# A change to a kernel

A Trainium2 kernel in raw Bass. Each change is traced through the code before it is run; then its result is given, and at the end why.

## The inputs

From the reference program:

~~~python
kernel_name = 'mk_adaln_d1_jaxref_r2_f5b9ad'
~~~

The reference program's inputs, by name, type and shape:

~~~text
L0_attn_x: float32 [2, 4096, 512]
L0_attn_win_f: float32 [2048, 512]
L0_attn_wconv_f: float32 [1024, 1, 4]
L0_attn_bconv_f: float32 [1024]
L0_attn_wx_f: float32 [64, 1024]
L0_attn_wdt_f: float32 [1024, 32]
L0_attn_bdt_f: float32 [1024]
L0_attn_Alog_f: float32 [1024, 16]
L0_attn_Dp_f: float32 [1024]
L0_attn_wout_f: float32 [512, 1024]
L0_attn_win_b: float32 [2048, 512]
L0_attn_wconv_b: float32 [1024, 1, 4]
L0_attn_bconv_b: float32 [1024]
L0_attn_wx_b: float32 [64, 1024]
L0_attn_wdt_b: float32 [1024, 32]
L0_attn_bdt_b: float32 [1024]
L0_attn_Alog_b: float32 [1024, 16]
L0_attn_Dp_b: float32 [1024]
L0_attn_wout_b: float32 [512, 1024]
L0_attn_wproj: float32 [512, 1024]
L0_attn_bproj: float32 [512]
L0_ffn_weight: float32 [512, 512]
L0_ffn_bias: float32 [512]
L0_c: float32 [2, 512]
L0_wmod: float32 [512, 3072]
~~~

## The kernel

This version passes the check below. Parts that the changes do not touch are left out, as marked.

~~~python
import concourse.bass as bass
from concourse import mybir
from contextlib import ExitStack
ACT = mybir.ActivationFunctionType
ALU = mybir.AluOpType
AX = mybir.AxisListType
EXP_LN = "natural_log_exp_and_others"
SILU = "silu_and_others"
f32 = mybir.dt.float32
u32 = mybir.dt.uint32
f8 = mybir.dt.float8e4
P = 128
D = 512
DI = 1024
N = 16
TAPS = 4
RANK = 32
# ... lines 18 to 20 left out
T = 512
TT = T // P
KD = D // P
MT = DI // P
NQ = N // 2
POS = MT * NQ
CH_DIR = ROWS // T
CHUNKS = 2 * CH_DIR
CH_SEQ = L // T
HALO = TAPS - 1
W_U = T + HALO
BLK = 32
NBLK = D // BLK
# ... lines 34 to 41 left out
NS, NA, NT = len(STRAIGHT), len(ASIDE), len(TURNED)
PLACES = 4
JOINS = {n: min(n // 2 + LATE, NQ - 1) for n in ASIDE}
HC, HR = 4, NA
KEPT_BEHIND = 4
AHEAD = 6
GROUP = 32
NG = P // GROUP
# ... lines 50 to 68 left out
BANK = {name: bank for name, at, bank in SCHEDULE}
BY_END = [name for name, at, bank in sorted(SCHEDULE, key=lambda entry: entry[1][-1])]
NUM = {name: e for e, name in enumerate(BY_END)}
LAST = {}
for e, (name, at, bank) in enumerate(SCHEDULE):
    earlier = [other for other, _, b in SCHEDULE[:e] if b == bank]
    LAST[name] = (earlier[-1], False) if earlier else ([other for other, _, b in SCHEDULE if b == bank][-1], True)
URGENT = [f"Z{j}" for j in range(MT)] + ["U3"]
# ... lines 77 to 79 left out
BY_ACT = [name for name in sorted(AT, key=lambda name: (TAKE[name], name not in URGENT, NUM[name])) if name[0] != "Y"]
EVA = len(BY_ACT)
NUM_ACT = {name: e for e, name in enumerate(BY_ACT)}
GATED = {7: (("Z", 0),), 15: (("Z", 1),), 23: (("Z", 2),), 31: (("C", 0), ("Z", 3)), 39: (("C", 2), ("Z", 4)),
         47: (("C", 4), ("Z", 5)), 53: (("C", 6), ("Z", 6)), 63: (("Z", 7),)}
# ... lines 85 to 92 stand in the diff
RING = 2
NORM_POS = 54
C_SCALE, C_SHIFT, C_KEEP, C_ROWS = 0, KD, 2 * KD, 2 * KD + 1
MODC = C_ROWS + 2 * TT
XR, XS = ROWS // P, ROWS // P // 2
def setup_stage(nc, io, dram):
    with ExitStack() as ctx:
        sb = lambda name, shape, dt=f32: ctx.enter_context(nc.sbuf_tensor(name, shape, dt))
        sem = lambda name: ctx.enter_context(nc.semaphore(name))
        ident = sb("su_ident", [P, P])
# ... lines 103 to 105 left out
        stack = sb("su_stack", [P, GROUP])
        taps, wtap = sb("su_taps", [P, 2, MT * NG]), sb("su_wtap", [P, 2, MT * NG, GROUP])
# ... lines 108 to 113 left out
        modt = sb("su_modt", [P, CHUNKS + 2, MODC])
# ... lines 115 to 120 left out
        loaded, wout_loaded = sem("su_loaded"), [sem("su_wout_loaded0"), sem("su_wout_loaded1")]
# ... lines 122 to 127 left out
        x_loaded, flip_made = [sem(f"su_x_loaded{k}") for k in range(8)], sem("su_flip_made")
# ... lines 129 to 171 left out
        def _(pool):
            pool.memset(ident[:], 0.0).then_inc(ident_made, 1)
            pool.wait_ge(ident_made, 1)
            pool.affine_select(out=ident[:], in_=ident[:], compare_op=ALU.not_equal, fill=1.0, base=0,
                               pattern=[[-1, P]], channel_multiplier=1).then_inc(ident_made, 1)
# ... lines 177 to 179 left out
            pool.affine_select(out=flip[:], in_=flip[:], compare_op=ALU.not_equal, fill=1.0, base=1 - P,
                               pattern=[[1, P]], channel_multiplier=1).then_inc(flip_made, 1)
            pool.memset(stack[:], 0.0).then_inc(stack_made, 1)
            for k in range(TAPS):
                pool.wait_ge(stack_made, k + 1)
                pool.affine_select(out=stack[:], in_=stack[:], compare_op=ALU.not_equal, fill=1.0, base=-k * GROUP,
                                   pattern=[[-1, GROUP]], channel_multiplier=1).then_inc(stack_made, 1)
# ... lines 187 to 241 left out
        def _(dve):
# ... lines 243 to 299 left out
            for lo, n in ((0, CH_DIR), (CHUNKS, 2)):
                nc.vector.tensor_scalar(modt[:, lo:lo + n, C_ROWS:C_ROWS + TT], by_chunk(rstd[:])[:, 0:n], -1.0, None, ALU.mult)
                ins = nc.vector.tensor_tensor(modt[:, lo:lo + n, C_ROWS + TT:MODC], by_chunk(rstd[:])[:, 0:n], mean[:, 0:n],
                                              ALU.mult)
            ins.then_inc(rows_kept, 1)
def scan_stage(nc, io, dram):
    with ExitStack() as ctx:
        sb = lambda name, shape, dt=f32: ctx.enter_context(nc.sbuf_tensor(name, shape, dt))
        ps = lambda name, shape: ctx.enter_context(nc.psum_tensor(name, shape, f32))
        sem = lambda name: ctx.enter_context(nc.semaphore(name))
        ident = sb("ident", [P, P])
        win_u, wtap = sb("win_u", [P, RING, KD, P]), sb("wtap", [P, RING, NG, GROUP])
        win_z, skip = sb("win_z", [P, 2, KD, P]), sb("skip", [P, 2, P])
        wx, wdt, comb = sb("wx", [P, MT, RANK + 2 * N]), sb("wdt", [RANK, DI]), sb("comb", [P, MT, D])
# ... lines 314 to 319 stand in the diff
        hT = sb("hT", [P, 2, KD, T])
        u = sb("u", [P, 2, MT, T])
        z = sb("z", [P, T])
        dbc = sb("dbc", [P, T])
# ... lines 324 to 327 left out
        hC, hR, turned = sb("hC", [P, HC, T]), sb("hR", [P, HR, T]), sb("turned", [P, NT, T])
        CT = sb("CT", [P, 2, TT, N])
# ... lines 330 to 334 left out
        bg = [ps("bg0", [P, T]), ps("bg1", [P, T]), ps("bg2", [P, T])]
        consts_made, cleared = sem("consts_made"), sem("cleared")
        x_loaded, wx_loaded, wdt_loaded = sem("x_loaded"), sem("wx_loaded"), sem("wdt_loaded")
        comb_loaded = [sem("comb_loaded0"), sem("comb_loaded1")]
        bconv_loaded, modt_loaded = sem("bconv_loaded"), sem("modt_loaded")
        A_loaded = [sem("A_loaded0"), sem("A_loaded1")]
        wu_loaded, wt_loaded = ([sem(f"wu_loaded{k}") for k in range(RING)], [sem(f"wt_loaded{k}") for k in range(RING)])
        pre_stored, hist_stored, tapped_loaded = ([sem("pre_stored0"), sem("pre_stored1")], sem("hist_stored"),
                                                  sem("tapped_loaded"))
# ... lines 344 to 347 left out
        bg_ready, bg_free = sem("bg_ready"), sem("bg_free")
        cur_loaded, hist_made = sem("cur_loaded"), sem("hist_made")
        u_made, z_made = sem("u_made"), sem("z_made")
        dl_exp, dl_ln, delta_made, du_made = sem("dl_exp"), sem("dl_ln"), sem("delta_made"), sem("du_made")
        dA_made, dBu_made, h_made = sem("dA_made"), sem("dBu_made"), sem("h_made")
# ... lines 353 to 359 stand in the diff
        freed = lambda i, name: i * EVA + (PRO + NUM_ACT[name] + 1)
        straight = lambda g, n: g * NS + (len([k for k in STRAIGHT if k < n]) + C0)
        aside = lambda g, n: g * NA + len([k for k in ASIDE if k < n])
        side = lambda g, n: g * len(SIDE) + len([k for k in SIDE if k < n])
        ring = lambda g, q: (g * NQ + q) % AHEAD
        KEEPING = [q for q in range(NQ) if 2 * q in STRAIGHT or 2 * q + 1 in STRAIGHT]
        kept = lambda g, q: g * len(KEEPING) + len([k for k in KEEPING if k < q])
# ... lines 367 to 375 stand in the diff
                sp.dma_start(wtap[:, m % RING].rearrange("p j c -> p (j c)"),
# ... lines 377 to 386 stand in the diff
                sp.dma_start(comb[:, half * TT:(half + 1) * TT, :],
                             dram["comb"][d][:, half * TT * D:(half + 1) * TT * D]).then_inc(comb_loaded[half], 16)
            def load_z(d, j):
                sp.dma_start(win_z[:, j % 2].rearrange("p k c -> p (k c)"), io["win"][d, MT + j]).then_inc(wz_loaded[j % 2], 16)
                sp.dma_start(skip[:, j % 2], dram["skip"][d, j]).then_inc(sk_loaded[j % 2], 16)
            def load_steps(d):
                sp.dma_start(wdt[:], io["wdtT"][d]).then_inc(wdt_loaded, 16)
                sp.dma_start(bdt[:], io["bdt"][:, d, :]).then_inc(wdt_loaded, 16)
            def load_BC(s, stored, last, turned, d):
                sp.dma_start(dram["bc"][s], dbc[RANK:RANK + 2 * N, :]).then_inc(dbc_stored, 16)
# ... lines 397 to 414 left out
            def chunk(i, s, rows, row0, d, d1, d2):
                for p in range(POS):
# ... lines 417 to 430 left out
                    if p % NQ == 1 and j > 0:
                        sp.wait_ge(bg_ready, ready(i, f"Y{j - 1}"))
                        load_z(d if j < MT - 1 else d1, (j + 1) % MT)
                    for tt in range(TT):
                        if p == TAKE[f"O{tt}"]:
                            sp.wait_ge(bg_free, freed(i, f"O{tt}"))
                            sp.dma_start(dram["part"][bass.ds(i * KD + tt, 1)].rearrange("a p t -> p (a t)"),
                                         outev[:, tt % 2, :]).then_inc(out_stored[tt % 2], 16)
                    if p == TAKE["O0"]:
                        sp.dma_start(cur[:], dram["modt"][:, 2:, :][:, bass.ds(i, 1), :].rearrange("p a c -> p (a c)")).then_inc(cur_loaded, 16)
                    for m in range(MT):
                        if p == AT[f"C{m}"][-1] + 1:
# ... lines 443 to 449 stand in the diff
                        if p == AT[f"U{m}"][-1] + 1 and m + RING < MT:
                            sp.wait_ge(bg_ready, ready(i, f"U{m}"))
                            load_wu(d1, m + RING)
                        if p == TAKE[f"U{m}"]:
# ... lines 454 to 462 stand in the diff
                        store_hist(s)
                    if p == TAKE["C7"] + 1:
                        sp.wait_ge(bg_free, freed(i, "C7"))
                        sp.dma_start(bconv[:], io["bconv"][:, d2, :]).then_inc(bconv_loaded, 16)
                    if p == TAKE["D7"] + 1:
                        sp.wait_ge(bg_free, freed(i, "D7"))
                        load_steps(d1)
                    if p == AT["X"][-1] + 1:
                        sp.wait_ge(bg_ready, ready(i, "X"))
                        sp.dma_start(wx[:], io["wx"][d2]).then_inc(wx_loaded, 16)
                    if p == POS - 1:
                        sp.wait_ge(bg_free, freed(i, "X"))
# ... lines 475 to 528 stand in the diff
                    chunk(q * 2 + s, s, "x", q * (2 * T) + (2 + s) * T, 0, 0, 0)
            chunk(CH_DIR - 2, 0, "x_reversed", 0, 0, 0, 1)
            chunk(CH_DIR - 1, 1, "x_reversed", T, 0, 1, 1)
            with sp.Fori(0, half) as q:
                for s in range(2):
                    chunk(q * 2 + (CH_DIR + s), s, "x_reversed", q * (2 * T) + (2 + s) * T, 1, 1, 1)
            for s in range(2):
                chunk(CHUNKS - 2 + s, s, "x", 0, 1, 1, 1)
            for tt in range(TT):
                sp.wait_ge(bg_free, EVA * CHUNKS + PRO + tt + 1)
# ... lines 539 to 573 stand in the diff
            pool.memset(z[:], 0.0).then_inc(consts_made, 1)
            for started, count in ((h_made, H0), (hC_made, C0), (hC_used, U0), (hR_used, R0), (state_saved, S0),
                                   (z_made, Z0), (hist_made, 1), (dA_made, DU0)):
                pool.sem_inc(started, count)
            def steps(g, m, s, made):
                pool.wait_ge(dl_ln, g + 1)
                pool.tensor_tensor(delta[:, m % 2, :], sp_a[:], sp_r[:], ALU.add).then_inc(delta_made, 1)
                pool.wait_ge(delta_made, g + 1)
                if m == 0:
                    pool.wait_ge(u_made, made)
                pool.tensor_tensor(du[:, m % 2, :], delta[:, m % 2, :], u[:, s, m, :], ALU.mult).then_inc(du_made, 1)
            steps(0, 0, 0, MT)
            for i in range(CHUNKS):
                s = i % 2
                for j in range(MT):
                    g = i * MT + j
                    pool.wait_ge(du_made, g + 1)
                    for q in range(NQ):
                        p = j * NQ + q
                        pool.wait_ge(h_made, g * N + 2 * (q + 1 - AHEAD) + H0)
                        before, pair = divmod(g * NQ + q - AHEAD, NQ)
# ... lines 595 to 614 left out
                        if q == 6:
                            m, ms = (j + 1, s) if j + 1 < MT else (0, 1 - s)
# ... lines 617 to 620 left out
        def _(act):
            def take_step(made, bank, g, m):
                act.wait_ge(bg_ready, made)
                if g > 0:
                    act.wait_ge(delta_made, g)
                act.activation(sp_r[:], bank[:], ACT.Relu, bias=bdt[:, m:m + 1])
                act.activation(sp_a[:], bank[:], ACT.Abs, bias=bdt[:, m:m + 1]).then_inc(bg_free, 1)
            def step_exp(taken):
                act.wait_ge(bg_free, taken)
                act.activation(sp_a[:], sp_a[:], ACT.Exp, scale=-1.0).then_inc(dl_exp, 1)
            def step_ln(g):
                act.wait_ge(dl_exp, g + 1)
                act.activation(sp_a[:], sp_a[:], ACT.Ln, bias=1.0).then_inc(dl_ln, 1)
            def take_hT(made, bank, k, slot, table):
                act.wait_ge(bg_ready, made)
                act.activation(hT[:, slot, k, :], bank[:], ACT.Identity, scale=table[:, C_SCALE + k:C_SCALE + k + 1],
# ... lines 637 to 647 stand in the diff
                act.wait_ge(bg_ready, made)
                act.activation(u[:, s, m, :], bank[:], ACT.Identity, bias=bconv[:, m:m + 1]).then_inc(bg_free, 1)
            def silu_u(taken, m, count, s):
                act.wait_ge(bg_free, taken)
                both = u[:, s, m:m + count, :].rearrange("p m t -> p (m t)")
                act.activation(both, both, ACT.Silu).then_inc(u_made, count)
            def take_z(made, bank, g):
                act.wait_ge(bg_ready, made)
                act.wait_ge(gated, g + 1)
                act.copy(z[:], bank[:]).then_inc(bg_free, 1)
            def silu_z(taken):
                act.wait_ge(bg_free, taken)
                act.activation(z[:], z[:], ACT.Silu).then_inc(z_made, 1)
            def take_dbc(made, bank):
                act.wait_ge(bg_ready, made)
                act.copy(dbc[0:RANK + 2 * N, :], bank[0:RANK + 2 * N, :]).then_inc(bg_free, 1)
            def take_CT(made, bank, slot):
                act.wait_ge(bg_ready, made)
                rows = bank[:].rearrange("p (t n) -> p t n", t=TT)
                act.copy(CT[:, slot], rows[:, :, RANK + N:RANK + 2 * N]).then_inc(bg_free, 1)
            def take_turned(made, bank, n, s):
                act.wait_ge(bg_ready, made)
                for tt in range(TT):
                    ins = act.mul(turned[:, TURNED.index(n), tt * P:(tt + 1) * P], bank[:, tt * P:(tt + 1) * P],
                                  CT[:, s, tt, n:n + 1])
                ins.then_inc(bg_free, 1)
# ... lines 674 to 691 stand in the diff
                if before in STRAIGHT:
                    act.wait_ge(hC_made, straight(tile, before + 1))
                    if before % 2 == 0 and before + 1 in STRAIGHT:
                        act.wait_ge(state_saved, kept(tile, before // 2 + 1) + S0)
                else:
                    act.wait_ge(h_made, tile * N + before + 1 + H0)
                act.activation(place(n)[:], delta[:, j % 2, :], ACT.Exp,
                               scale=A[:, i % 2, j * N + n:j * N + n + 1]).then_inc(dA_made, 1)
            def keep_state(g, j, n):
                if n in SIDE:
                    act.wait_ge(h_made, g * N + n + 1 + H0)
                    act.copy(state[:, j * N + n:j * N + n + 1], dBu[:, ring(g, n // 2), n % 2, T - 1:T]).then_inc(side_saved, 1)
            def take(name, i, s, g):
                kind, k, made, bank = name[0], int(name[1:] or 0), ready(i, name), bg[BANK[name]]
                if kind == "D":
                    if k == 0:
                        act.wait_ge(wdt_loaded, i * 32 + 64)
                    take_step(made, bank, g + 1, k)
                if kind == "O":
                    if k == 0:
# ... lines 712 to 721 stand in the diff
                    take_dbc(made, bank)
                if kind == "T":
                    take_turned(made, bank, k % N, s)
                if kind == "K":
                    take_CT(made, bank, 1 - s)
                if kind == "H":
# ... lines 728 to 766 stand in the diff
                act.wait_ge(bg_free, freed(i - 1, "K"))
                act.wait_ge(A_loaded[s], i // 2 * 16 + 16)
                for j in range(MT):
                    g = i * MT + j
                    m, ms = (j + 1, s) if j + 1 < MT else (0, 1 - s)
                    act.wait_ge(delta_made, g + 1)
                    for q in range(NQ):
# ... lines 774 to 800 left out
                        for tt in range(TT):
                            if p == NORM_POS + tt:
                                normalize(i + 2, tt, cur)
            take_yT(MT * CHUNKS - 1, EV * (CHUNKS - 1) + PRO + NUM["Y6"] + 1)
            act.wait_ge(gain_loaded, CHUNKS * 16 + 16)
            for tt in range(TT):
                take_out(EV * CHUNKS + PRO + tt + 2, bg[tt % 2], CHUNKS, tt, CHUNKS * 32 + (tt // 2) * 16 + O0)
        @block.tensor
        def _(pe):
            def bank_free(i, name):
                before, earlier = LAST[name]
                c = i - 1 if earlier else i
                if before[0] == "Y":
                    pe.wait_ge(gated, c * MT + (int(before[1:]) + 2 if before != "Y7" else 1))
# ... lines 815 to 826 stand in the diff
                per = len(range(m % RING, MT, RING))
                pe.wait_ge(wu_loaded[m % RING], (c * per + m // RING + 1) * 16)
                if m == 0 and c > 0:
                    pe.wait_ge(bg_free, freed(c - 2, "H3"))
                for k in ks:
                    ins = nc.tensor.matmul(bank[:], win_u[:, m % RING, k, :], hT[:, slot, k, :],
                                           start=(k == 0), stop=(k == KD - 1))
                if ks[-1] == KD - 1:
# ... lines 835 to 849 stand in the diff
                pe.wait_ge(wz_loaded[j % 2], loads)
                for k in ks:
                    ins = nc.tensor.matmul(bank[:], win_z[:, j % 2, k, :], hT[:, slot, k, :],
                                           start=(k == 0), stop=(k == KD - 1))
# ... lines 854 to 862 stand in the diff
                    ins.then_inc(bg_ready, 1)
            def transpose_C(bank):
                for tt in range(TT):
                    ins = nc.tensor.matmul(bank[:, tt * P:(tt + 1) * P], dbc[:, tt * P:(tt + 1) * P], ident[:],
                                           start=True, stop=True, is_transpose=True, skip_group_check=True)
                ins.then_inc(bg_ready, 1)
            def transpose_state(bank, g, n):
                pe.wait_ge(h_made, g * N + n + 1 + H0)
                for tt in range(TT):
                    ins = nc.tensor.matmul(bank[:, tt * P:(tt + 1) * P], dBu[:, ring(g, n // 2), n % 2, tt * P:(tt + 1) * P],
                                           ident[:], start=True, stop=True, is_transpose=True, skip_group_check=True)
                ins.then_inc(bg_ready, 1)
# ... lines 875 to 907 left out
            def background(i, s, p):
                for name, at, own in SCHEDULE:
                    bank, kind, k = bg[own], name[0], int(name[1:] or 0)
                    for piece in range(len(at)):
# ... lines 912 to 928 left out
                        if kind == "X":
                            project_dbc(bank, i + 1, 1 - s, part(MT))
                        if kind == "K":
                            pe.wait_ge(bg_free, freed(i, "X"))
                            transpose_C(bank)
                        if kind == "D":
                            if k == 0:
                                pe.wait_ge(bg_free, freed(i, "X"))
                                pe.wait_ge(wdt_loaded, i * 32 + 64)
                            project_step(bank, k)
                        if kind == "O":
                            project_out(bank, i, k, 1 - s, part(MT))
                        if kind == "H":
# ... lines 942 to 957 stand in the diff
                    pe.wait_ge(bg_free, PRO_NUM["X"] + 1)
                    transpose_C(bank)
                if name == "D0":
                    pe.wait_ge(bg_free, PRO_NUM["X"] + 1)
                    pe.wait_ge(wdt_loaded, 32)
                    project_step(bank, 0)
            pe.wait_ge(bg_free, PRO)
            for i in range(CHUNKS):
                s = i % 2
                for j in range(MT):
                    g = i * MT + j
                    for q in range(NQ):
# ... lines 970 to 976 left out
                        for n in (2 * q, 2 * q + 1):
                            if n in STRAIGHT:
                                pe.wait_ge(hC_made, straight(g, n + 1))
                                add_state(hC[:, (j * NS + STRAIGHT.index(n)) % HC, :], n == 0).then_inc(hC_used, 1)
            pe.wait_ge(bg_free, EVA * CHUNKS + PRO)
            turn_back(bg[OWN_BANK], MT * CHUNKS - 1, MT - 1, 1, 64 * CHUNKS + 16, EVA * CHUNKS + PRO)
            for tt in range(TT):
                if tt >= 2:
                    pe.wait_ge(bg_free, EVA * CHUNKS + PRO + tt - 1)
                project_out(bg[tt % 2], CHUNKS, tt, 1, range(MT))
        @block.vector
        def _(dve):
            def gate(made, bank, g, m, s):
                dve.wait_ge(bg_ready, made)
# ... lines 991 to 997 stand in the diff
                    g = i * MT + j
                    if i % CH_SEQ:
                        dve.wait_ge(side_saved, side(g - MT + 1, 0))
                    for q in range(NQ):
# ... lines 1002 to 1004 left out
                        for k in range(2):
# ... lines 1006 to 1008 left out
                            to = dBu[:, ring(g, q), k, :] if n in SIDE else place(n)[:]
                            nc.vector.tensor_tensor_scan(to, place(n)[:], dBu[:, ring(g, q), k, :],
# ... lines 1011 to 1033 left out
def final_stage(nc, io, dram, out):
    PAIRS = ROWS // (2 * P)
    HALF = PAIRS // NB
    SLOTS = 4
    with ExitStack() as ctx:
        sb = lambda name, shape, dt=f32: ctx.enter_context(nc.sbuf_tensor(name, shape, dt))
        ps = lambda name, shape: ctx.enter_context(nc.psum_tensor(name, shape, f32))
        sem = lambda name: ctx.enter_context(nc.semaphore(name))
        ident = sb("f_ident", [P, P])
# ... lines 1043 to 1052 left out
        scale = sb("f_scale", [P, 2, 4 * NBLK])
# ... lines 1054 to 1059 left out
        per = ps("f_per", [P, 3, 4 * NBLK])
        amax, own, rscale = per[:, 0, :], per[:, 1, :], per[:, 2, :]
        consts_made, small, wmod_loaded, w_in = sem("f_consts"), sem("f_small"), sem("f_wmodl"), sem("f_win")
# ... lines 1063 to 1066 left out
        loaded = [sem(f"f_loaded{k}") for k in range(SLOTS)]
# ... lines 1068 to 1128 left out
        def _(pool):
            pool.memset(ident[:], 0.0).then_inc(consts_made, 1)
            pool.wait_ge(consts_made, 1)
            pool.affine_select(out=ident[:], in_=ident[:], compare_op=ALU.not_equal, fill=1.0, base=0,
                               pattern=[[-1, P]], channel_multiplier=1)
# ... lines 1134 to 1162 left out
        def _(act):
# ... lines 1164 to 1174 left out
            def normalize(r, a):
                act.wait_ge(stats_made, r + 1)
                wait_past(act, nrm_made, r)
                act.activation(rstd[:], mv[:, :, 1], ACT.Ln, bias=eps[:, 0:1]).then_inc(log_made, 1)
                act.wait_ge(log_made, r + 1)
                act.activation(rstd[:], rstd[:], ACT.Exp, scale=-0.5).then_inc(rstd_made, 1)
                act.wait_ge(rstd_made, r + 1)
                act.mul(minus_rstd[:], rstd[:], -1.0).then_inc(negated, 1)
                act.wait_ge(negated, r + 1)
                for t in range(2):
                    ins = act.mul(nb[:, t:t + 1], mv[:, t, 0:1], minus_rstd[:, t:t + 1])
                ins.then_inc(nb_made, 1)
                act.wait_ge(nb_made, r + 1)
                wait_past(act, ratio_made, r - 1)
                for t in range(2):
                    ins = act.activation(nrm[:, a % 2, t, :], x1[:, a % SLOTS, t, :], ACT.Identity, scale=rstd[:, t:t + 1],
                                         bias=nb[:, t:t + 1])
                ins.then_inc(nrm_made, 1)
# ... lines 1193 to 1372 left out
def program(nc, io, out):
    dram = {
        "comb": nc.dram_tensor("comb_scratch", (2, P, MT * D), f32).ap(),
        "wtap": nc.dram_tensor("wtap_scratch", (2, MT, P, NG * GROUP), f32).ap(),
        "pre": nc.dram_tensor("pre_scratch", (2, MT, P, W_U), f32).ap(),
        "skip": nc.dram_tensor("skip_scratch", (2, MT, P, P), f32).ap(),
        "modt": nc.dram_tensor("mod_scratch", (P, CHUNKS + 2, MODC), f32).ap(),
        "gain": nc.dram_tensor("gain_scratch", (P, CHUNKS, 2 * KD), f32).ap(),
        "A": nc.dram_tensor("A_scratch", (P, 2, MT * N), f32).ap(),
        "bc": nc.dram_tensor("bc_scratch", (2, 2 * N, T), f32).ap(),
        "part": nc.dram_tensor("part_scratch", ((CHUNKS + 1) * KD, P, T), f32).ap(),
# ... lines 1384 to 1387 left out
def kernel(**inputs):
# ... lines 1389 to 1393 left out
    columns = lambda w: w.reshape(MT, P, -1).transpose(1, 0, 2)
    layouts = {
        "x": a["L0_attn_x"].reshape(ROWS, D),
        "x_reversed": a["L0_attn_x"].reshape(ROWS, D)[::-1],
        "cT": a["L0_c"].T,
        "wmod": a["L0_wmod"],
        "win": np.stack([w.T.reshape(KD, P, 2 * MT, P).transpose(2, 1, 0, 3).reshape(2 * MT, P, KD * P)
# ... lines 1401 to 1406 stand in the diff
        "bdt": np.stack([columns(w)[:, :, 0] for w in both("bdt")], 1),
        "Alog": np.stack([columns(w).reshape(P, MT * N) for w in both("Alog")], 1),
        "Dp": np.stack([columns(w)[:, :, 0] for w in both("Dp")], 1),
        "wout": np.stack(both("wout")),
# ... lines 1411 to 1413 left out
        "bias": a["L0_ffn_bias"],
    }
    nc = bacc.Bacc("TRN2", target_bir_lowering=False, num_devices=1, dynamic_dma_scratch_size=8192)
    arrays, io = {}, {}
    for name, v in layouts.items():
        arrays[f"in_{name}"] = np.ascontiguousarray(v)
        io[name] = nc.dram_tensor(f"in_{name}", v.shape, mybir.dt.from_np(v.dtype), kind="ExternalInput").ap()
# ... lines 1421 to 1424 left out
~~~

## The check

Each version is built for the chip and then run in the instruction-level simulator with its race detector on. The run must end, and the outputs must be finite and agree with the reference within bounds. A version can fail by a data race, a semaphore race, a deadlock, NaN or inf, wrong values, a read of memory that it has not written, or a refusal by the build. The simulator fills memory that was never written with NaN and refuses most reads of bytes that still belong to an earlier tile.

## Change 1, to the kernel above

~~~diff
--- before.py
+++ after.py
@@ -85,8 +85,7 @@
 assert all(TAKE[f"{kind}{m + (kind == 'C')}"] < p + (kind == "Z") and (kind == "C" or p // NQ == m) for p in GATED for kind, m in GATED[p])
 assert sorted(m for p in GATED for kind, m in GATED[p] if kind == "C") == list(range(0, MT, 2))
 assert sorted(m for p in GATED for kind, m in GATED[p] if kind == "Z") == list(range(MT))
-PROLOGUE = (["H0", "H1", "H2", "H3", "U0", "U1", "U2", "C0", "U3", "C1", "U4", "C2", "U5", "C3", "U6", "C4", "U7", "C5",
-             "C6", "C7", "X", "K", "D0", "H0'", "H1'", "H2'", "H3'"])
+PROLOGUE = ([f"H{k}" for k in range(KD)] + [f"U{m}" for m in range(MT)] + ["X", "D0", "K"] + [f"H{k}'" for k in range(KD)])
 PRO = len(PROLOGUE)
 PRO_NUM = {name: e for e, name in enumerate(PROLOGUE)}
 assert all(LAST[name][0][0] != "Y" for name in LAST if LAST[name][1])
@@ -314,6 +313,7 @@
         bconv, bdt, A = sb("bconv", [P, MT]), sb("bdt", [P, MT]), sb("A", [P, 2, MT * N])
         modt, cur = sb("modt", [P, 2, MODC]), sb("cur", [P, MODC])
         gain = sb("gain", [P, 2 * KD])
+        taps = sb("taps", [P, MT, TAPS])
         xin, tapped = comb[:, 0:TT, :], comb[:, TT:2 * TT, :]
         pre, hist = sb("pre", [P, 2, T]), sb("hist", [P, MT, HALO])
         outev = pre
@@ -353,7 +353,8 @@
         hR_made, hR_used, side_saved = sem("hR_made"), sem("hR_used"), sem("side_saved")
         hC_made, hC_used, state_saved = sem("hC_made"), sem("hC_used"), sem("state_saved")
         yT_taken, gated = sem("yT_taken"), sem("gated")
-        gain_loaded, tapped_too = sem("gain_loaded"), sem("tapped_too")
+        gain_loaded, taps_loaded, conv_added = sem("gain_loaded"), sem("taps_loaded"), sem("conv_added")
+        second_loaded = sem("second_loaded")
         block = ctx.enter_context(nc.Block())
         H0, C0, U0, R0, S0, Z0, O0, DU0 = 2 * AHEAD, HC, HC, HR, 2, 1, 16, 1
         ready = lambda i, name: i * EV + (PRO + NUM[name] + 1)
@@ -367,9 +368,9 @@
         place = lambda n: dA[n % PLACES]
         @block.sync
         def _(sp):
-            def load_x(rows, row0):
+            def load_x(rows, row0, place=xin, there=x_loaded):
                 for tt in range(TT):
-                    sp.dma_start(xin[:, tt, :], io[rows][bass.ds(row0 + tt * P, P), :]).then_inc(x_loaded, 16)
+                    sp.dma_start(place[:, tt, :], io[rows][bass.ds(row0 + tt * P, P), :]).then_inc(there, 16)
             def load_wu(d, m):
                 sp.dma_start(win_u[:, m % RING].rearrange("p k c -> p (k c)"), io["win"][d, m]).then_inc(wu_loaded[m % RING], 16)
             def load_wt(d, m):
@@ -377,10 +378,10 @@
                              dram["wtap"][d, m]).then_inc(wt_loaded[m % RING], 16)
             def store_pre(par, m):
                 sp.dma_start(dram["pre"][par, m][:, HALO:], pre[:, m % 2, :]).then_inc(pre_stored[m % 2], 16)
-            def load_tapped(par, m, place=tapped, there=tapped_loaded):
+            def load_tapped(par, m):
                 rows = dram["pre"][par, m].rearrange("(j c) w -> c j w", c=GROUP)
                 for k in range(TAPS):
-                    sp.dma_start(place[k * GROUP:(k + 1) * GROUP, :, :], rows[:, :, k:k + T]).then_inc(there, 16)
+                    sp.dma_start(tapped[k * GROUP:(k + 1) * GROUP, :, :], rows[:, :, k:k + T]).then_inc(tapped_loaded, 16)
             def store_hist(par):
                 sp.dma_start(dram["pre"][par].rearrange("m p w -> p m w")[:, :, 0:HALO], hist[:]).then_inc(hist_stored, 16)
             def load_comb(d, half):
@@ -443,7 +444,7 @@
                             sp.wait_ge(bg_ready, ready(i, f"C{m}"))
                             if m + 1 < MT:
                                 load_wt(d1, m + 1)
-                                sp.wait_ge(pre_stored[(m + 1) % 2], i * 64 + ((m + 1) // 2) * 16 + 80)
+                                sp.wait_ge(pre_stored[(m + 1) % 2], i * 64 + ((m + 1) // 2) * 16 + 16)
                                 load_tapped(1 - s, m + 1)
                             else:
                                 load_comb(d, 1)
@@ -454,9 +455,9 @@
                             sp.wait_ge(bg_free, freed(i, f"U{m}"))
                             store_pre(1 - s, m)
                             if m == 0:
-                                sp.wait_ge(hist_stored, i * 16 + 48)
+                                sp.wait_ge(hist_stored, i * 16 + 16)
                                 sp.dma_start(A[:, 1 - s], dram["A"][:, d1, :]).then_inc(A_loaded[1 - s], 16)
-                                sp.wait_ge(pre_stored[0], i * 64 + 80)
+                                sp.wait_ge(pre_stored[0], i * 64 + 16)
                                 load_tapped(1 - s, 0)
                     if p == TAKE["U7"] + 1:
                         sp.wait_ge(hist_made, i * MT + 2 * MT + 1)
@@ -475,54 +476,28 @@
                         load_BC(1 - s, i * 16 + 32, i * MT + MT - 1, ready(i, "H3"), d)
             for k in range(2):
                 sp.sem_inc(out_stored[k], O0)
+            sp.dma_start(modt[:], dram["modt"][:, 0:2, :]).then_inc(modt_loaded, 16)
             load_x("x", 0)
-            sp.dma_start(modt[:], dram["modt"][:, 0:2, :]).then_inc(modt_loaded, 16)
+            for m in range(RING):
+                load_wu(0, m)
+            sp.dma_start(taps[:], io["taps"]).then_inc(taps_loaded, 16)
+            load_x("x", T, tapped, second_loaded)
             sp.dma_start(cur[:], dram["modt"][:, 1, :]).then_inc(cur_loaded, 16)
             sp.dma_start(gain[:], dram["gain"][:, 0, :]).then_inc(gain_loaded, 16)
-            for m in range(RING):
-                load_wu(0, m)
-            for m in range(RING):
-                load_wt(0, m)
             sp.dma_start(bconv[:], io["bconv"][:, 0, :]).then_inc(bconv_loaded, 16)
             sp.dma_start(wx[:], io["wx"][0]).then_inc(wx_loaded, 16)
             load_steps(0)
             sp.dma_start(A[:, 0], dram["A"][:, 0, :]).then_inc(A_loaded[0], 16)
             load_z(0, 0)
             sp.dma_start(skip[:, 1], dram["skip"][0, 7]).then_inc(sk_loaded[1], 16)
-            sp.wait_ge(consts_made, 2)
-            for par in range(2):
-                store_hist(par)
-            sp.wait_ge(bg_ready, PRO_NUM["H3"] + 1)
-            load_x("x", T)
-            sp.wait_ge(hist_stored, 32)
-            for m in range(MT + 1):
-                if m + RING < MT:
-                    sp.wait_ge(bg_ready, PRO_NUM[f"U{m}"] + 1)
-                    load_wu(0, m + RING)
-                if m < MT:
-                    sp.wait_ge(bg_free, PRO_NUM[f"U{m}"] + 1)
-                    store_pre(0, m)
-                if m == 0:
-                    continue
-                before = m - 1
-                if before >= 2:
-                    sp.wait_ge(bg_ready, PRO_NUM[f"C{before - 2}"] + 1)
-                    load_wt(0, before)
-                sp.wait_ge(pre_stored[before % 2], (before // 2) * 16 + 16)
-                if before % 2:
-                    load_tapped(0, before, hC, tapped_too)
-                else:
-                    load_tapped(0, before)
+            for m in range(RING, MT):
+                sp.wait_ge(bg_ready, PRO_NUM[f"U{m - RING}"] + 1)
+                load_wu(0, m)
             sp.wait_ge(hist_made, MT + 1)
             store_hist(1)
-            sp.wait_ge(bg_ready, PRO_NUM["C7"] + 1)
-            load_comb(0, 1)
-            sp.wait_ge(bg_free, PRO_NUM["C7"] + 1)
-            sp.dma_start(bconv[:], io["bconv"][:, 0, :]).then_inc(bconv_loaded, 16)
-            sp.wait_ge(bg_ready, PRO_NUM["X"] + 1)
-            sp.dma_start(wx[:], io["wx"][0]).then_inc(wx_loaded, 16)
             sp.wait_ge(bg_free, PRO_NUM["X"] + 1)
             load_BC(0, 16, None, PRO, 0)
+            load_comb(0, 1)
             half = CH_DIR // 2 - 1
             with sp.Fori(0, half) as q:
                 for s in range(2):
@@ -539,35 +514,35 @@
                 sp.dma_start(dram["part"][CHUNKS * KD + tt], outev[:, tt % 2, :]).then_inc(out_stored[tt % 2], 16)
             for k in range(2):
                 sp.wait_ge(out_stored[k], 32 * (CHUNKS + 1) + O0)
-            sp.wait_ge(x_loaded, 16 * TT * (CHUNKS + 2))
+            sp.wait_ge(x_loaded, 16 * TT * (CHUNKS + 1))
+            sp.wait_ge(second_loaded, 16 * TT)
             for q in range(NQ):
                 sp.wait_ge(B_loaded[q], 16 * (CHUNKS + 1))
                 sp.wait_ge(C_loaded[q], 16 * (CHUNKS + 1))
             for k in range(RING):
-                for loaded in (wu_loaded, wt_loaded):
-                    sp.wait_ge(loaded[k], 16 * len(range(k, MT, RING)) * (CHUNKS + 1))
+                sp.wait_ge(wu_loaded[k], 16 * len(range(k, MT, RING)) * (CHUNKS + 1))
+                sp.wait_ge(wt_loaded[k], 16 * len(range(k, MT, RING)) * CHUNKS)
             for k in range(2):
                 sp.wait_ge(wz_loaded[k], 64 * CHUNKS + 16 * (1 - k))
                 sp.wait_ge(sk_loaded[k], 64 * CHUNKS + 16)
                 sp.wait_ge(A_loaded[k], 8 * CHUNKS + 16 * (1 - k))
                 sp.wait_ge(comb_loaded[k], 16 * (CHUNKS + 1))
-                sp.wait_ge(pre_stored[k], 64 * (CHUNKS + 1))
-            sp.wait_ge(hist_stored, 16 * (CHUNKS + 3))
-            sp.wait_ge(tapped_loaded, 16 * TAPS * MT * CHUNKS + 8 * TAPS * MT)
+                sp.wait_ge(pre_stored[k], 64 * CHUNKS)
+            sp.wait_ge(hist_stored, 16 * (CHUNKS + 1))
+            sp.wait_ge(tapped_loaded, 16 * TAPS * MT * CHUNKS)
             sp.wait_ge(wdt_loaded, 32 * (CHUNKS + 1))
             sp.wait_ge(gain_loaded, 16 * (CHUNKS + 1))
             sp.wait_ge(cur_loaded, 16 * (CHUNKS + 1))
-            sp.wait_ge(tapped_too, 8 * TAPS * MT)
-            sp.wait_ge(bconv_loaded, 16 * (CHUNKS + 2))
-            sp.wait_ge(wx_loaded, 16 * (CHUNKS + 2))
+            sp.wait_ge(taps_loaded, 16)
+            sp.wait_ge(bconv_loaded, 16 * (CHUNKS + 1))
+            sp.wait_ge(wx_loaded, 16 * (CHUNKS + 1))
         @block.gpsimd
         def _(pool):
             pool.memset(ident[:], 0.0).then_inc(consts_made, 1)
             pool.wait_ge(consts_made, 1)
             pool.affine_select(out=ident[:], in_=ident[:], compare_op=ALU.not_equal, fill=1.0, base=0,
-                               pattern=[[-1, P]], channel_multiplier=1)
+                               pattern=[[-1, P]], channel_multiplier=1).then_inc(consts_made, 1)
             pool.memset(state[:], 0.0)
-            pool.memset(hist[:], 0.0)
             pool.memset(u[:, 1], 0.0)
             pool.memset(turned[:], 0.0)
             pool.memset(dbc[:], 0.0)
@@ -637,11 +612,11 @@
                                bias=table[:, C_SHIFT + k:C_SHIFT + k + 1]).then_inc(bg_free, 1)
             def take_u(made, bank, c, m, stored):
                 act.wait_ge(bg_ready, made)
-                if m < 2 and c > 0:
+                if m < 2:
                     act.wait_ge(out_stored[m], c * 32 + O0)
                 act.wait_ge(hist_stored, stored)
-                if c > 0 or m >= 2:
-                    act.wait_ge(pre_stored[m % 2], c * 64 + (m // 2) * 16)
+                if c > 1 or m >= 2:
+                    act.wait_ge(pre_stored[m % 2], c * 64 + (m // 2) * 16 - 64)
                 act.mul(hist[:, m, :], bank[:, T - HALO:T], cur[:, C_KEEP:C_KEEP + 1]).then_inc(hist_made, 1)
                 act.copy(pre[:, m % 2, :], bank[:]).then_inc(bg_free, 1)
             def take_conv(made, bank, m, s):
@@ -674,18 +649,20 @@
             def take_out(made, bank, c, tt, stored):
                 act.wait_ge(bg_ready, made)
                 act.wait_ge(out_stored[tt % 2], stored)
-                if tt < 2:
-                    act.wait_ge(pre_stored[tt], c * 64 + 64)
+                if tt < 2 and c > 0:
+                    act.wait_ge(pre_stored[tt], c * 64)
                 act.activation(outev[:, tt % 2, :], bank[:], ACT.Identity, scale=gain[:, tt:tt + 1],
                                bias=gain[:, KD + tt:KD + tt + 1]).then_inc(bg_free, 1)
             def take_yT(g, last_read):
                 act.wait_ge(hC_used, straight(g + 1, 0))
                 act.wait_ge(bg_ready, last_read)
                 act.copy(yt[:], yT[:]).then_inc(yT_taken, 1)
-            def normalize(c, tt, table):
-                if tt == 0:
-                    act.wait_ge(x_loaded, c * (16 * TT) + 16 * TT)
-                act.activation(xin[:, tt, :], xin[:, tt, :], ACT.Identity, scale=table[:, C_ROWS + tt:C_ROWS + tt + 1],
+            def normalize(c, tt, table, place=xin):
+                if tt == 0 and c == 1:
+                    act.wait_ge(second_loaded, 16 * TT)
+                if tt == 0 and c != 1:
+                    act.wait_ge(x_loaded, max(c - 1, 0) * (16 * TT) + 16 * TT)
+                act.activation(place[:, tt, :], place[:, tt, :], ACT.Identity, scale=table[:, C_ROWS + tt:C_ROWS + tt + 1],
                                bias=table[:, C_ROWS + TT + tt:C_ROWS + TT + tt + 1]).then_inc(ln_done, 1)
             def step_dA(g, i, j, n):
                 before, tile = (n - PLACES, g) if n >= PLACES else (n - PLACES + N, g - 1)
@@ -712,10 +689,10 @@
                         act.wait_ge(gain_loaded, i * 16 + 16)
                     take_out(made, bank, i, k, i * 32 + (k // 2) * 16 + O0)
                 if kind == "U":
-                    take_u(made, bank, i + 1, k, i * 16 + 48)
+                    take_u(made, bank, i + 1, k, i * 16 + 16)
                 if kind == "C":
                     if k == 0:
-                        act.wait_ge(bconv_loaded, i * 16 + 32)
+                        act.wait_ge(bconv_loaded, i * 16 + 16)
                     take_conv(made, bank, k, 1 - s)
                 if kind == "X":
                     act.wait_ge(dbc_stored, i * 16 + 16)
@@ -728,39 +705,29 @@
                     take_hT(made, bank, k, s, cur)
                 if kind == "Z":
                     take_z(made, bank, g)
-            nc.scalar.preload_act_table_set(EXP_LN)
-            act.wait_ge(consts_made, 2)
-            act.wait_ge(cleared, 1)
             act.wait_ge(modt_loaded, 16)
             for tt in range(TT):
                 normalize(0, tt, modt[:, 0, :])
+            for k in range(KD):
+                e = PRO_NUM[f"H{k}"]
+                take_hT(e + 1, bg[e % 3], k, 0, modt[:, 0, :])
+            for tt in range(TT):
+                normalize(1, tt, modt[:, 1, :], tapped)
+            nc.scalar.preload_act_table_set(SILU)
+            act.wait_ge(bconv_loaded, 16)
+            for m in range(MT):
+                act.wait_ge(bg_free, PRO_NUM[f"U{m}"] + 1)
+                act.activation(u[:, 0, m, :], u[:, 0, m, :], ACT.Silu, bias=bconv[:, m:m + 1]).then_inc(u_made, 1)
+            nc.scalar.preload_act_table_set(EXP_LN)
+            act.wait_ge(consts_made, 3)
+            act.wait_ge(cleared, 1)
+            take_dbc(PRO_NUM["X"] + 1, bg[PRO_NUM["X"] % 3])
+            act.wait_ge(wdt_loaded, 32)
+            take_step(PRO_NUM["D0"] + 1, bg[PRO_NUM["D0"] % 3], 0, 0)
+            take_CT(PRO_NUM["K"] + 1, bg[PRO_NUM["K"] % 3], 0)
+            step_exp(PRO_NUM["D0"] + 1)
+            step_ln(0)
             act.wait_ge(cur_loaded, 16)
-            act.wait_ge(bconv_loaded, 16)
-            for e, name in enumerate(PROLOGUE):
-                bank, k = bg[e % 2], int(name[1:2] or 0)
-                if name[0] == "H" and e < KD:
-                    take_hT(e + 1, bank, k, 0, modt[:, 0, :])
-                elif name[0] == "H":
-                    take_hT(e + 1, bank, k, 1, modt[:, 1, :])
-                elif name[0] == "U":
-                    take_u(e + 1, bank, 0, k, 32)
-                elif name[0] == "C":
-                    take_conv(e + 1, bank, k, 0)
-                    if k == MT - 1:
-                        nc.scalar.preload_act_table_set(SILU)
-                        silu_u(e + 1, 0, MT, 0)
-                        nc.scalar.preload_act_table_set(EXP_LN)
-                elif name == "X":
-                    take_dbc(e + 1, bank)
-                elif name == "K":
-                    take_CT(e + 1, bank, 0)
-                else:
-                    act.wait_ge(wdt_loaded, 32)
-                    take_step(e + 1, bank, 0, 0)
-                    step_exp(e + 1)
-                    step_ln(0)
-                    for tt in range(TT):
-                        normalize(1, tt, modt[:, 1, :])
             act.wait_ge(bg_free, PRO)
             for i in range(CHUNKS):
                 s = i % 2
@@ -815,12 +782,12 @@
                 else:
                     pe.wait_ge(bg_free, freed(c, before))
             def bank_free_before(e):
-                if e >= 2:
-                    pe.wait_ge(bg_free, e - 1)
-            def transpose_x(bank, k, c):
+                if e >= 3:
+                    pe.wait_ge(bg_free, e - 2)
+            def transpose_x(bank, k, c, place=xin):
                 pe.wait_ge(ln_done, c * TT + TT)
                 for tt in range(TT):
-                    ins = nc.tensor.matmul(bank[:, tt * P:(tt + 1) * P], xin[:, tt, k * P:(k + 1) * P], ident[:],
+                    ins = nc.tensor.matmul(bank[:, tt * P:(tt + 1) * P], place[:, tt, k * P:(k + 1) * P], ident[:],
                                            start=True, stop=True, is_transpose=True, skip_group_check=True)
                 ins.then_inc(bg_ready, 1)
             def project_u(bank, c, m, slot, ks):
@@ -835,15 +802,10 @@
                     ins.then_inc(bg_ready, 1)
             def convolve(bank, c, m):
                 per = len(range(m % RING, MT, RING))
-                pe.wait_ge(wt_loaded[m % RING], (c * per + m // RING + 1) * 16)
-                place = tapped
-                if c == 0:
-                    pe.wait_ge(tapped_too if m % 2 else tapped_loaded, (m // 2 + 1) * (16 * TAPS))
-                    place = hC if m % 2 else tapped
-                else:
-                    pe.wait_ge(tapped_loaded, (c * MT + (m + 1 - MT // 2)) * (16 * TAPS))
+                pe.wait_ge(wt_loaded[m % RING], ((c - 1) * per + m // RING + 1) * 16)
+                pe.wait_ge(tapped_loaded, ((c - 1) * MT + m + 1) * (16 * TAPS))
                 for j in range(NG):
-                    ins = nc.tensor.matmul(bank[j * GROUP:(j + 1) * GROUP, :], wtap[:, m % RING, j, :], place[:, j, :],
+                    ins = nc.tensor.matmul(bank[j * GROUP:(j + 1) * GROUP, :], wtap[:, m % RING, j, :], tapped[:, j, :],
                                            start=True, stop=True)
                 ins.then_inc(bg_ready, 1)
             def project_z(bank, j, slot, loads, ks):
@@ -854,9 +816,12 @@
                 if ks[-1] == KD - 1:
                     ins.then_inc(bg_ready, 1)
             def project_dbc(bank, c, s, ms):
-                pe.wait_ge(wx_loaded, c * 16 + 16)
-                pe.wait_ge(u_made, c * MT + ms[-1] + 1)
+                pe.wait_ge(wx_loaded, c * 16 if c > 0 else 16)
+                if c > 0:
+                    pe.wait_ge(u_made, c * MT + ms[-1] + 1)
                 for m in ms:
+                    if c == 0:
+                        pe.wait_ge(u_made, m + 1)
                     ins = nc.tensor.matmul(bank[0:RANK + 2 * N, :], wx[:, m, :], u[:, s, m, :],
                                            start=(m == 0), stop=(m == MT - 1))
                 if ms[-1] == MT - 1:
@@ -942,16 +907,16 @@
                             transpose_x(bank, k, i + 2)
             pe.wait_ge(consts_made, 2)
             for e, name in enumerate(PROLOGUE):
-                bank, k = bg[e % 2], int(name[1:2] or 0)
+                bank, k = bg[e % 3], int(name[1:2] or 0)
                 bank_free_before(e)
-                if name[0] == "H":
-                    transpose_x(bank, k, 0 if e < KD else 1)
+                if name[0] == "H" and e < KD:
+                    transpose_x(bank, k, 0)
+                if name[0] == "H" and e >= KD:
+                    transpose_x(bank, k, 1, tapped)
                 if name[0] == "U":
                     if k == 0:
                         pe.wait_ge(bg_free, PRO_NUM["H3"] + 1)
                     project_u(bank, 0, k, 0, range(KD))
-                if name[0] == "C":
-                    convolve(bank, 0, k)
                 if name == "X":
                     project_dbc(bank, 0, 0, range(MT))
                 if name == "K":
@@ -991,7 +956,24 @@
                 dve.wait_ge(z_made, g + 1 + Z0)
                 nc.vector.tensor_tensor(u[:, s, m, :], bank[:], z[:], ALU.mult).then_inc(gated, 1)
             nc.vector.memset(yT[:], 0.0).then_inc(cleared, 1)
-            dve.wait_ge(consts_made, 2)
+            dve.wait_ge(consts_made, 3)
+            dve.wait_ge(taps_loaded, 16)
+            for m in range(MT):
+                e, into = PRO_NUM[f"U{m}"], u[:, 0, m, :]
+                dve.wait_ge(bg_ready, e + 1)
+                nc.vector.tensor_scalar(into, bg[e % 3][:], taps[:, m, HALO:TAPS], None, ALU.mult).then_inc(conv_added, 1)
+                nc.vector.tensor_copy(hist[:, m, :], bg[e % 3][:, T - HALO:T]).then_inc(hist_made, 1)
+                for back in range(1, TAPS):
+                    dve.wait_ge(conv_added, m * HALO + back)
+                    nc.vector.scalar_tensor_tensor(into[:, back:], bg[e % 3][:, 0:T - back], taps[:, m, HALO - back:TAPS - back],
+                                                   into[:, back:], ALU.mult, ALU.add).then_inc(conv_added if back < HALO else bg_free, 1)
+            dve.wait_ge(modt_loaded, 16)
+            dve.wait_ge(bg_free, PRO_NUM["K"] + 1)
+            for k in range(KD):
+                e = PRO_NUM[f"H{k}'"]
+                dve.wait_ge(bg_ready, e + 1)
+                nc.vector.tensor_scalar(hT[:, 1, k, :], bg[e % 3][:], modt[:, 1, C_SCALE + k:C_SCALE + k + 1],
+                                        modt[:, 1, C_SHIFT + k:C_SHIFT + k + 1], ALU.mult, ALU.add).then_inc(bg_free, 1)
             for i in range(CHUNKS):
                 s = i % 2
                 for j in range(MT):
@@ -1401,6 +1383,7 @@
                          for w in both("win")]),
         "wconv": np.stack([w.reshape(MT * NG, GROUP, TAPS).transpose(2, 1, 0).reshape(P, MT * NG)
                            for w in both("wconv")], 1),
+        "taps": columns(a["L0_attn_wconv_f"]),
         "bconv": np.stack([columns(w)[:, :, 0] for w in both("bconv")], 1),
         "wx": np.stack([w.T.reshape(MT, P, -1).transpose(1, 0, 2) for w in both("wx")]),
         "wdtT": np.stack([w.T for w in both("wdt")]),
~~~

### Trace

**1. The hunks, in order.**
- PROLOGUE: C entries go; the order becomes H0-3, U0-7, X, D0, K, H0'-3'. PRO falls to 19.
- New SBUF `taps` [P, MT, TAPS], 128 bytes per partition.
- Semaphores: `tapped_too` goes; `taps_loaded`, `conv_added`, `second_loaded` come.
- `load_x` gains `place` and `there`; `load_tapped` loses its own.
- Chunk waits on `pre_stored` and `hist_stored` fall.
- SP prologue: the second x goes to `tapped`; stores and tap loads go; `load_comb(0,1)` moves last.
- SP final waits are recounted.
- Pool: `consts_made` reaches 3; the `hist` memset goes.
- ACT: `take_u`, `take_out`, `normalize`, the bconv wait and the prologue change.
- PE: three banks; `place` in `transpose_x`; recounted `convolve` and `project_dbc`.
- DVE: chunk 0's convolution, its `hist`, and hT slot 1.
- Host: `taps` layout.

**2. Do the three banks and `bg_free` stay in order?** Entry e uses `bg[e % 3]` and waits `pe.wait_ge(bg_free, e - 2)`, so entry e-3 is released if increments arrive in entry order.
- H0-H3 are incremented by ACT: counts 1-4. U0 (e=4, bank 1) waits for 4, so DVE's first increment follows all of ACT's.
- U0-U7 are DVE's: 5-12. X (e=12, bank 0) waits 10, and in `project_dbc` `u_made` up to 8; ACT's last Silu waits `bg_free` 12. ACT's X is therefore count 13.
- D0 (bank 1) waits 13. K (bank 2) waits 12, then 13. ACT takes D0, then K: 14, 15.
- H0' (e=15, bank 0) waits 13, H1' 14, H2' 15, H3' 16. DVE waits for 15 before taking any H', giving 16-19.

No value can be met by another engine's increment. PE and ACT both wait for 19 before the loop.

**3. The DVE convolution.** For m=0, `tensor_scalar` makes `conv_added` 1. Back=1 waits 1 and makes 2; back=2 waits 2 and makes 3; back=3 waits 3 and increments `bg_free`. For m=4 the waits are 13, 14, 15; for m=7 they are 22, 23, 24. Three increments per m match `m * HALO`.

The Trainium skill, on VectorE, says the pipeline drain does not make a same-engine read after write safe; each read of `into` here carries a semaphore wait, which answers it. The `hist` copy also reads the bank, but sits before back=3 in VectorE's strict FIFO, and has its own `hist_made`.

**4. Operands and values.** `scalar_tensor_tensor` reads one PSUM tensor, one SBUF tensor and a [P,1] SBUF scalar: within the PSUM page's limit of one PSUM tensor input. Output is fp32 SBUF, shapes T-back on both sides. Tap 3 meets the current column, tap 3-back the column `back` earlier; the first columns have no history, equal to the former zero `hist`. Bias comes with the Silu, after `bconv_loaded` 16. `columns` gives [P, MT, 4]. The key lookup that builds `a` is left out.

The copy drops the factor `C_KEEP`. That is right if chunk 1 continues the same sequence; L's definition is left out, though `if i % CH_SEQ` treats continuation as normal.

**5. First writes and constants.** The ident memset, affine_select and z memset make `consts_made` 1, 2, 3. PE's wait for 2 covers `ident`. DVE and ACT wait for 3 before u and `dbc`, so the pool memsets precede them. ACT's earlier normalizing touches only loaded x and `modt`. `hist` needs no memset: DVE writes all eight slices before `store_hist(1)`, which waits 9 (pool's 1 plus 8). ACT's next `hist` increment needs `hist_stored` 16, after that store.

**6. Chunk counts on SP and ACT.**
- `pre_stored`: no prologue stores. For i=0, m=0 waits 16; `load_tapped` for m+1=1 waits 16 on slot 1, for m+1=2 waits 32 on slot 0. For i=1 the base is 64, four stores earlier.
- `take_u`: c=1, m=2 waits 16; c=2, m=0 waits 64. Slots 0 and 1 at c=1 wait `out_stored` 48, chunk 0's two stores plus O0.
- `take_out`: c=1 waits 64, the end waits 64*CHUNKS; both equal the stores made.
- `hist_stored`: i=0 needs the prologue store, 16; i=1 needs 32, after chunk 0's `store_hist(0)`. Chunk 2 is the first reader of `pre[0]`, so the removed initial store is not missed.

**7. x loads.** `normalize(0)` waits `x_loaded` 64; c=1 waits `second_loaded` 64; c=2 waits 128, the prologue plus chunk 0. Each is a full sum of four DMAs. `ln_done` is 4, then 8, matching `c * TT + TT`.

**8. Is `tapped` overwritten too early?** H3' reads it as late as bg_ready 19. `load_comb(0, 1)` follows `load_BC(0, 16, None, PRO, 0)`, whose waiting lines are left out. Its argument PRO stands where chunks pass `ready(i, "H3")`, a `bg_ready` count. If that wait is inside, as the signature indicates, the later DMA on SP issues after H3' has been read.

**9. Weights.** wx: one prologue load; X in chunk 0 waits `c * 16` = 16, in chunk 1 waits 32, after one reload. bconv: the same pattern, 16 then 32. wtap: `convolve` at c=1, m=0 waits 16 on slot 0. The printed chunk loads m=1..7; the m=0 load is left out, but the old total of eight per chunk requires it. wu: `load_wu(0, m)` waits U(m-2) ready, four per slot.

**10. Deadlock and table sets.** SP's wait for `bg_free` X+1 needs only loads issued before it. D0 needs `load_steps`, already issued. ACT waits on DVE, DVE on PE's U, and neither waits on SP's tail. For the sets, Identity precedes the explicit SILU preload and is filler in every set, by the ScalarE page; EXP_LN returns before step_exp.

DVE writes hT slot 1 before count 19, so chunk 0's U reads finished data.

**11. Weighing.** No fault was found in the printed lines. The riskiest new access is `load_comb(0, 1)` over the normalized chunk 1 in `tapped`, closed by `load_BC(0, 16, None, PRO, 0)` ahead of it, on left-out lines. Next come the dropped `C_KEEP` and the hidden wtap load. The forecast is that the version passes.

Verdict before the run: it passes the check (chance of passing: 80 in 100).

### Result

The version passed the check. It also gave the right result on a Trainium2 chip.

## Why change 1 passed

A near version failed with a semaphore race:

~~~text
SemaphoreRace: Activation (I-15883) waits for semaphore $141 x_loaded >= 64, which can be met by SP (I-570) (incremented it to 16), SP (I-571) (incremented it to 32), SP (I-572) (incremented it to 48), SP (I-573) (incremented it to 64) and also by SP (I-577) (incremented it to 80), SP (I-578) (incremented it to 96), SP (I-579) (incremented it to 112), SP (I-580) (incremented it to 128): on hardware the wait may pass after either.
~~~

From that version to this one:

~~~diff
--- before.py
+++ after.py
@@ -355,4 +355,5 @@
         yT_taken, gated = sem("yT_taken"), sem("gated")
         gain_loaded, taps_loaded, conv_added = sem("gain_loaded"), sem("taps_loaded"), sem("conv_added")
+        second_loaded = sem("second_loaded")
         block = ctx.enter_context(nc.Block())
         H0, C0, U0, R0, S0, Z0, O0, DU0 = 2 * AHEAD, HC, HC, HR, 2, 1, 16, 1
@@ -368,7 +369,7 @@
         @block.sync
         def _(sp):
-            def load_x(rows, row0, place=xin):
+            def load_x(rows, row0, place=xin, there=x_loaded):
                 for tt in range(TT):
-                    sp.dma_start(place[:, tt, :], io[rows][bass.ds(row0 + tt * P, P), :]).then_inc(x_loaded, 16)
+                    sp.dma_start(place[:, tt, :], io[rows][bass.ds(row0 + tt * P, P), :]).then_inc(there, 16)
             def load_wu(d, m):
                 sp.dma_start(win_u[:, m % RING].rearrange("p k c -> p (k c)"), io["win"][d, m]).then_inc(wu_loaded[m % RING], 16)
@@ -481,5 +482,5 @@
                 load_wu(0, m)
             sp.dma_start(taps[:], io["taps"]).then_inc(taps_loaded, 16)
-            load_x("x", T, tapped)
+            load_x("x", T, tapped, second_loaded)
             sp.dma_start(cur[:], dram["modt"][:, 1, :]).then_inc(cur_loaded, 16)
             sp.dma_start(gain[:], dram["gain"][:, 0, :]).then_inc(gain_loaded, 16)
@@ -514,5 +515,6 @@
             for k in range(2):
                 sp.wait_ge(out_stored[k], 32 * (CHUNKS + 1) + O0)
-            sp.wait_ge(x_loaded, 16 * TT * (CHUNKS + 2))
+            sp.wait_ge(x_loaded, 16 * TT * (CHUNKS + 1))
+            sp.wait_ge(second_loaded, 16 * TT)
             for q in range(NQ):
                 sp.wait_ge(B_loaded[q], 16 * (CHUNKS + 1))
@@ -657,6 +659,8 @@
                 act.copy(yt[:], yT[:]).then_inc(yT_taken, 1)
             def normalize(c, tt, table, place=xin):
-                if tt == 0:
-                    act.wait_ge(x_loaded, c * (16 * TT) + 16 * TT)
+                if tt == 0 and c == 1:
+                    act.wait_ge(second_loaded, 16 * TT)
+                if tt == 0 and c != 1:
+                    act.wait_ge(x_loaded, max(c - 1, 0) * (16 * TT) + 16 * TT)
                 act.activation(place[:, tt, :], place[:, tt, :], ACT.Identity, scale=table[:, C_ROWS + tt:C_ROWS + tt + 1],
                                bias=table[:, C_ROWS + TT + tt:C_ROWS + TT + tt + 1]).then_inc(ln_done, 1)
~~~

The easiest place to break was the moment of the second x load. The earlier kernel issued `load_x("x", T)` only after `sp.wait_ge(bg_ready, PRO_NUM["H3"] + 1)`, so `normalize(0, ...)` had already passed its wait. The change issues it early, with no such wait, into `tapped`.

The near version let both loads raise `x_loaded`. The message names the four first DMAs (I-570 to I-573, to 64) and the four second ones (I-577 to I-580, to 128) as both able to meet `x_loaded >= 64`. In that version ACT waits on `x_loaded` in `normalize`, for `c * (16 * TT) + 16 * TT`, which is 64 only for c = 0, so I-15883 is that wait.

Here `load_x("x", T, tapped, second_loaded)` gives the second load its own semaphore. The wait for c = 1 is `second_loaded` 64, c = 0 waits `x_loaded` 64, and c = 2 waits 128, from `max(c - 1, 0) * (16 * TT) + 16 * TT`. The final total falls to `16 * TT * (CHUNKS + 1)`.

The rule is in the message, and the DMA page says the same: with two DMAs in flight on one semaphore, a later one's increments can fill a wait meant for the earlier one, so loads that are waited for separately need separate semaphores, unless the later one's increments are ordered after the wait or after the increments that the wait counts. The four DMAs of one load may share one, because the wait is for their full sum.

The trace in hindsight. One phrase of step 7 proved false here. Step 7 decided the point that mattered, and its counts (64, 64, 128) recount right, but it says only that each wait is "a full sum of four DMAs", which is wrong for 128: that is the sum of eight, four from each of two loads. It does not ask whether the second load's DMAs could have filled a shared count, which is what the separate semaphore prevents.

Steps 8 and 9 rested on left-out lines: the waits inside `load_BC`, and the loading of wtap's m = 0. Step 4 left the dropped `C_KEEP` open. The pass and the chip run settle these for the tested shapes only.

To carry over. When a load moves ahead of the consumer that used to be waited for, check that its DMAs do not raise the semaphore on which that consumer still waits, unless they are ordered after the increments which that wait counts, and recount every later threshold if a new semaphore takes them over.
